# A change to a kernel

A Trainium2 kernel in raw Bass. Each change is traced through the code before it is run; then its result is given, and at the end why.

## The inputs

From the reference program:

~~~python
kernel_name = 'mk_macaron_d1_jaxref_r4_09c233'
~~~

The reference program's inputs, by name, type and shape:

~~~text
L0_attn_hidden: float32 [2, 4096, 256]
L0_attn_Wq: float32 [256, 256]
L0_attn_Wk: float32 [256, 256]
L0_attn_Wv: float32 [256, 256]
L0_attn_conv_q: float32 [256, 4]
L0_attn_conv_k: float32 [256, 4]
L0_attn_conv_v: float32 [256, 4]
L0_attn_Wb: float32 [16, 256]
L0_attn_Wa: float32 [16, 256]
L0_attn_A_log: float32 [16]
L0_attn_dt_bias: float32 [16]
L0_attn_Wg: float32 [256, 256]
L0_attn_norm_w: float32 [16]
L0_attn_Wo: float32 [256, 256]
L0_ffn_W_r: float32 [256, 256]
L0_ffn_W_k: float32 [256, 256]
L0_ffn_W_v: float32 [256, 256]
L0_ffn_mu_r: float32 [256]
L0_ffn_mu_k: float32 [256]
~~~

## The kernel

This version passes the check below. Parts that the changes do not touch are left out, as marked.

~~~python
from contextlib import ExitStack
import numpy as np
import concourse.bass as bass
from concourse import mybir
F32 = mybir.dt.float32
ACT = mybir.ActivationFunctionType
ALU = mybir.AluOpType
AX_X = mybir.AxisListType.X
B, SEQ, H, NH = 2, 4096, 256, 16
D = H // NH
C = 16
KC = 4
P = 128
TG = 128
GROUPS = SEQ // TG
M = H // P
HB = B * TG
COLS = M * HB
PACKS = COLS // C
NCH = TG // C
# ... lines 21 to 36 stand in the diff
            return ctx.enter_context(nc.sbuf_tensor(name, shape, dt))
        def sem(name):
            return ctx.enter_context(nc.semaphore(name))
        w = {n: sb(f"w_{n}", [P, M, H]) for n in wts}
# ... lines 41 to 45 left out
        normw, eps5, eps6, eps_o, one = (headp[:, i:i + 1] for i in range(5))
# ... lines 47 to 50 left out
        msk = sb("msk", [P, 3, C])
# ... lines 52 to 57 stand in the diff
        XN = [sb(f"XN{i}", [P, B * H]) for i in range(3)]
        XT = [sb(f"XT{i}", [P, M * B, 1 + TG]) for i in range(2)]
        YT = sb("YT", [P, M, B, CT + TG])
        Y3 = YT[:].rearrange("p m b t -> p (m b) t")
        XK = [sb(f"XK{i}", [P, COLS]) for i in range(2)]
        XR = [sb(f"XR{i}", [P, COLS]) for i in range(2)]
        KA, R = XK, XR
        CV = [sb(f"CV{i}", [P, COLS]) for i in range(3)]
        SK = sb("SK", [P, COLS])
# ... lines 67 to 79 stand in the diff
        TZ = sb("TZ", [P, 2, 2, C, C])
# ... lines 81 to 90 stand in the diff
        st = sb("st", [P, 3, B, 6])
# ... lines 92 to 102 left out
        eg = sb("eg", [P, PACKS])
        eg4 = sb("eg4", [P, PACKS, HT])
        ps = ctx.enter_context(nc.psum_tensor("ps", [P, 8 * BANK], F32))
        def bank(i):
            return ps[:, i * BANK:(i + 1) * BANK]
        names = ("first_in ffn_in mix_in x_in out_stored zeroed setup_act xt1_ps yt_ps xt3_ps k1_ps r1_ps v1_ps k3_ps r3_ps v3_ps "
                 "q_ps k_ps v_ps g_ps ssk_ps oss_ps wo_ps eq_ps d_ps hal1 hal3 haly rstd1 rstd2 rstd3 "
# ... lines 110 to 116 stand in the diff
            return bass.AP(tensor=ap.tensor, offset=ap.offset, ap=[list(ap.ap[0])] + [list(d) for d in dims])
        def packs(ap2):
            return ap2.rearrange("p (k c) -> p k c", c=C)
        def along(ap2, n=C):
            return vw(ap2, list(ap2.ap[1]), [0, n])
        def over_packs(ap2):
            return vw(ap2, [0, PACKS], list(ap2.ap[1]))
        x_v = x.rearrange("b (g p) c -> g p b c", p=P)
        o_v = out.rearrange("b (g p) c -> g p b c", p=P)
        class Steps:
            def __init__(self, eng, semaphore):
                self.eng, self.sem, self.k = eng, semaphore, 0
            def done(self, ins):
                ins.then_inc(self.sem, 1)
                self.k += 1
# ... lines 132 to 135 left out
        def on(segment, g, *args):
            if 0 <= g < GROUPS:
                segment(g, *args)
# ... lines 139 to 176 left out
        def _(pe):
            mm = nc.tensor.matmul
# ... lines 179 to 205 left out
            def pairs(o, n, stat, pk, mov, **flags):
                t = stat.shape[2] * C
                for q in range(P // t):
                    rows = slice(q * t, (q + 1) * t)
                    last = mm(ps[rows, o:o + n], stat[rows, pk].rearrange("p s c -> p (s c)"), mov[rows], **flags)
                return last
# ... lines 212 to 220 left out
            def t_product(g, q):
                if q == 0:
                    pe.wait_ge(s["tp"], g + 1)
                pe.wait_ge(s["gram_used"], 4 * g + q // 2 + 1)
# ... lines 225 to 231 left out
                bk = PS["t0"] if q < 4 else PS["t1"]
                for pk in range(q * RING // 2, (q + 1) * RING // 2):
                    last = pairs(bk * BANK + pk % C * U, U, T2, pk, GK[:, pk, C:], start=True, stop=True)
# ... lines 235 to 259 stand in the diff
                pe.wait_ge(s["th1"], g + 1)
# ... lines 261 to 282 stand in the diff
                    pe.wait_ge(s["mix_in"], 16 * (len(MIX_IN) + 7))
# ... lines 284 to 289 left out
                if g >= 2:
                    pe.wait_ge(s["mt"], 4 * g - 6)
# ... lines 292 to 306 left out
            def q_proj(g):
# ... lines 308 to 314 left out
                conv_cols((PS["qc0"], PS["qc1"]), w["q"])
                for b in range(B):
                    for k in range(M):
# ... lines 318 to 344 stand in the diff
                if g >= 3:
                    pe.wait_ge(s["relu3"], g - 2)
                for ub in range(M * B):
                    o, c0 = PS["eq"] * BANK + ub * P, (ub % B) * NH * C + ub // B * P
# ... lines 349 to 372 left out
            def gram0(g):
# ... lines 374 to 377 left out
                for i in range(RING):
                    pk = 0 * RING + i
# ... lines 380 to 394 left out
            def gram1(g):
# ... lines 396 to 400 left out
                for i in range(RING):
                    pk = 1 * RING + i
                    last = pairs(PS["gr1"] * BANK + i * 3 * C, 3 * C, K4, pk, KQI[g % 2][:, :, pk * C:(pk + 1) * C], start=True, stop=True)
                last.then_inc(s["gram_ps"], 1)
            def gram2(g):
                pe.wait_ge(s["k_slots"], 4 * g + 4)
                pe.wait_ge(s["silu_q"], g + 1)
                for i in range(RING):
                    pk = 2 * RING + i
                    last = pairs(PS["gr2"] * BANK + i * 3 * C, 3 * C, K4, pk, KQI[g % 2][:, :, pk * C:(pk + 1) * C], start=True, stop=True)
                last.then_inc(s["gram_ps"], 1)
            def gram3(g):
                pe.wait_ge(s["k_slots"], 4 * g + 4)
                pe.wait_ge(s["silu_q"], g + 1)
                for i in range(RING):
                    pk = 3 * RING + i
# ... lines 417 to 427 left out
            def ffn3_r(g):
                pe.wait_ge(s["xr3"], g + 1)
                if g < GROUPS - 4:
                    pe.wait_ge(s["x1"], g + 5)
                if g == GROUPS - 4:
                    pe.wait_ge(s["z"], g + 4)
# ... lines 434 to 455 stand in the diff
                pe.wait_ge(s["yt"], g + 1)
                if g:
                    pe.wait_ge(s["gram_used"], 4 * g - 2)
# ... lines 459 to 480 left out
            for step in range(GROUPS + 5):
# ... lines 482 to 494 left out
                on(d_product1, step - 3)
# ... lines 496 to 541 stand in the diff
            af = nc.scalar.activation
            own = Steps(act, s["act_step"])
            def root(u, signal):
                own.done(af(lnv[:, u], mv[:, u, :, 1], ACT.Ln, bias=eps5))
                own.settle()
                af(rstd[:, u], lnv[:, u], ACT.Exp, scale=-0.5).then_inc(signal, 1)
            def in_slots(dst, src, signal):
                for i in range(dst.shape[2]):
                    col = slot4[:, i:i + 1] if dst.shape[2] == HT else slot[:, i:i + 1]
                    af(dst[:, :, i, :], packs(src), ACT.Copy, scale=col).then_inc(signal, 1)
# ... lines 552 to 572 left out
            def k_slots(g):
# ... lines 574 to 603 left out
            def exp_d(g):
                act.wait_ge(s["d_ps"], g + 1)
                if g:
                    act.wait_ge(s["gram_used"], 4 * g)
                    act.wait_ge(s["em"], g)
                af(E[:], bank(PS["dd"]), ACT.Exp).then_inc(s["e"], 1)
# ... lines 610 to 616 stand in the diff
            def norm3(g):
# ... lines 618 to 623 left out
            def relu1(g):
# ... lines 625 to 627 left out
                af(KA[0][:], bank(PS["k1"]), ACT.Relu).then_inc(s["relu1"], 1)
            def xt3(g):
                act.wait_ge(s["hal3"], g + 1)
                act.wait_ge(s["xt3_ps"], g + 1)
                nc.scalar.copy(XT[1][:, :, 1:], bank(PS["xt3"]).rearrange("p (a t) -> p a t", t=TG)).then_inc(s["xt3"], 1)
            def silu_q(g):
# ... lines 634 to 640 stand in the diff
                af(CV[2][:], CV[2][:], ACT.Silu).then_inc(s["silu_v"], 1)
            def square_q(g):
# ... lines 643 to 645 left out
                af(SQ[g % 3][:], KQI[g % 2][:, 1, :], ACT.Square, scale=Q_IN_EPS).then_inc(s["sq_q"], 1)
            def silu_k(g):
                act.wait_ge(s["ck"], CT * M * (g + 1))
                af(CV[1][:], CV[1][:], ACT.Silu).then_inc(s["silu_k"], 1)
            def gate(g):
                act.wait_ge(s["g_ps"], g + 1)
                if g >= 4:
                    act.wait_ge(s["ot"], g - 3)
                af(GS[g % NGS][:], bank(PS["g"]), ACT.Silu).then_inc(s["gs"], 1)
            def tanh1(g):
                act.wait_ge(s["r1_ps"], g + 1)
# ... lines 657 to 667 stand in the diff
                    act.wait_ge(s["x3"], g)
                af(R[1][:], bank(PS["r3"]), ACT.Tanh, scale=0.5).then_inc(s["th3"], 1)
# ... lines 670 to 705 left out
            def halo_y(g):
# ... lines 707 to 712 left out
                nc.scalar.copy(Y3[:, :, 0:CT], Y3[:, :, TG:TG + CT]).then_inc(s["haly"], 1)
            def tap_v(g):
                act.wait_ge(s["v_ps"], g + 1)
                if g:
                    act.wait_ge(s["vt"], g)
                d4 = CV[2][:].rearrange("p (m b t) -> p m b t", m=M, b=B)
                for m in range(M):
                    o = (PS["vc0"], PS["vc1"])[m] * BANK
                    src = ps[:, o:o + B * (CT + TG)].rearrange("p (b t) -> p b t", b=B)[:, :, 0:TG]
# ... lines 722 to 731 stand in the diff
                own.settle()
                af(RK[:], RK[:], ACT.Exp, scale=-0.5).then_inc(s["rnk"], 1)
            def o_root(g):
                act.wait_ge(s["oss_ps"], g + 1)
# ... lines 736 to 766 stand in the diff
# ... lines 767 to 790 left out
            for step in range(GROUPS + 5):
# ... lines 792 to 816 left out
# ... lines 817 to 832 stand in the diff
# ... lines 833 to 835 left out
        def _(pool):
            tt = nc.gpsimd.tensor_tensor
            def g_ident(g):
# ... lines 839 to 845 stand in the diff
            def square3(g):
                pool.wait_ge(s["relu3"], g + 1)
                tt(KA[1][:], KA[1][:], KA[1][:], ALU.mult).then_inc(s["ka3"], 1)
            def o_sum(g):
                pool.wait_ge(s["osq"], g + 1)
                pool.wait_ge(s["sq_q"], g + 1)
                tt(OSQ[:], OSQ[:], SQ[g % 3][:], ALU.add).then_inc(s["o_sum"], 1)
            def gate_norm(g):
                pool.wait_ge(s["ro"], g + 1)
                pool.wait_ge(s["gs"], g + 1)
                if g:
                    pool.wait_ge(s["ot"], g)
                tt(GS[g % NGS][:], GS[g % NGS][:], RO[:], ALU.mult).then_inc(s["rg"], 1)
            def q_decayed(g):
# ... lines 860 to 867 stand in the diff
                    pool.wait_ge(s["stat1"], g)
                tt(packs(LD[:]), along(cz[:, BH:2 * BH]), over_packs(diag), ALU.mult).then_inc(s["ld"], 1)
            def stat0(g):
# ... lines 871 to 873 left out
                tt(packs(ST[:]), packs(GB[:]), vw(after_j, [0, BH], [1, C]), ALU.mult).then_inc(s["stat0"], 1)
            def stat1(g):
                pool.wait_ge(s["stat0"], g + 1)
                pool.wait_ge(s["ld"], g + 1)
                tt(ST[:], ST[:], LD[:], ALU.subtract).then_inc(s["stat1"], 1)
# ... lines 879 to 887 left out
            def g_diag(g):
# ... lines 889 to 891 left out
                tt(packs(GD[:]), packs(EQ[:]), over_packs(diag), ALU.mult).then_inc(s["gd"], 1)
            nc.gpsimd.memset(TZ[:], 0.0).then_inc(s["zeroed"], 1)
            pool.wait_ge(s["zeroed"], N_ZERO)
            for step in range(GROUPS + 4):
# ... lines 896 to 902 left out
# ... lines 903 to 910 stand in the diff
            own = Steps(ve, s["vec_step"])
            def chained(ins):
                own.done(ins)
# ... lines 914 to 931 left out
            def mix(f, kind, dst, signal):
                diff = XR[f][:].rearrange("p (a t) -> p a t", t=TG)
                d3 = dst[:].rearrange("p (a t) -> p a t", t=TG)
                for m in range(M):
                    rows = slice(m * B, (m + 1) * B)
# ... lines 937 to 956 left out
            def solve_mul(g, j):
# ... lines 958 to 963 left out
                tt(pr, a_j, t_j, ALU.mult).then_inc(s["sol"], 1)
            def solve_sub(g, j):
# ... lines 966 to 980 stand in the diff
                    ve.wait_ge(s["t_ps"], 8 * g)
                nc.vector.transpose(vw(T2[:], [C, 2], [1, C], [U, PACKS]),
                                    vw(TZ[:], [2 * C * C, 2], [1, C], [C, U])).then_inc(s["tp"], 1)
            def conv_v(g):
                ve.wait_ge(s["tapv"], g + 1)
# ... lines 986 to 991 left out
            def k_normed(g):
                ve.wait_ge(s["rnk"], g + 1)
                ve.wait_ge(s["silu_k"], g + 1)
                if g >= 2:
                    ve.wait_ge(s["k_slots"], 4 * g - 4)
                    ve.wait_ge(s["gram_ps"], 4 * g - 4)
                tt(KQI[g % 2][:, 0, :], CV[1][:], RK[:], ALU.mult).then_inc(s["khat"], 1)
            def x3(g):
# ... lines 1000 to 1004 left out
                chained(stt(R[1][:], R[1][:], 1.0, bank(PS["v3"]), ALU.add, ALU.mult))
                stt(xf, R[1][:], 0.25, xf, ALU.mult, ALU.add).then_inc(s["x3"], 1)
            def o_norm(g):
# ... lines 1008 to 1014 stand in the diff
                    ve.wait_ge(s["xn2"], g)
                stt(nmr[:, 1], mv[:, 1, :, 0], -1.0, rstd[:, 1], ALU.mult, ALU.mult).then_inc(s["nm2"], 1)
            def soft_low(g):
# ... lines 1018 to 1021 left out
                stt(cz[:], uz[:], -1.0, ez[:], ALU.add, ALU.subtract).then_inc(s["sp"], 1)
            def soft_part(g):
                ve.wait_ge(s["sp"], 5 * g + 1)
                tt(cz[:], cz[:], ru[:], ALU.mult).then_inc(s["sp"], 1)
            def soft_log(g):
                ve.wait_ge(s["sp"], 5 * g + 2)
                tt(cz[:], lu[:], cz[:], ALU.subtract).then_inc(s["sp"], 1)
            def soft_max(g):
                ve.wait_ge(s["sp"], 5 * g + 3)
                stt(cz[:], Z[:], 0.0, cz[:], ALU.max, ALU.add).then_inc(s["sp"], 1)
            def d_out0(g):
                ve.wait_ge(s["kd_ps"], 4 * g + 1)
# ... lines 1034 to 1044 stand in the diff
            def stats1(g):
# ... lines 1046 to 1049 left out
            def d_out1(g):
                ve.wait_ge(s["mt"], 4 * g + 1)
                ve.wait_ge(s["kd_ps"], 4 * g + 2)
# ... lines 1053 to 1063 stand in the diff
                    ve.wait_ge(s["xn1"], g)
                stt(nmr[:, 0], mv[:, 0, :, 0], -1.0, rstd[:, 0], ALU.mult, ALU.mult).then_inc(s["nm1"], 1)
            def d_out2(g):
                ve.wait_ge(s["mt"], 4 * g + 2)
                ve.wait_ge(s["kd_ps"], 4 * g + 3)
# ... lines 1069 to 1090 stand in the diff
                xf = X[g % NX][:].rearrange("p b c -> p (b c)")
                tt(xf, xf, bank(PS["wo"]), ALU.add).then_inc(s["x2"], 1)
# ... lines 1093 to 1112 left out
            def gates_in(g):
# ... lines 1114 to 1118 left out
                tt(vw(Z[:, 0:BH], [NH, B], [1, NH]), vw(ps[:, o:o + B * 2 * NH], [2 * NH, B], [1, NH]),
                   vw(dt_b, [NH, B], [1, NH]), ALU.add).then_inc(s["z_a"], 1)
                ts(vw(Z[:, BH:2 * BH], [NH, B], [1, NH]), vw(ps[:, o + NH:o + B * 2 * NH], [2 * NH, B], [1, NH]), -1.0, None,
                   ALU.mult).then_inc(s["z"], 1)
            def conv_q(g):
                ve.wait_ge(s["tapq"], g + 1)
                conv(g, 0, (PS["qc0"], PS["qc1"]), s["cq"])
            def g_reduce(g):
                ve.wait_ge(s["gd"], g + 1)
# ... lines 1128 to 1134 stand in the diff
                    ve.wait_ge(s["xn3"], g)
                stt(nmr[:, 2], mv[:, 2, :, 0], -1.0, rstd[:, 2], ALU.mult, ALU.mult).then_inc(s["nm3"], 1)
# ... lines 1137 to 1139 left out
            def mix_k3(g):
                ve.wait_ge(s["xt3"], g + 1)
                if g:
                    ve.wait_ge(s["v3_ps"], g)
                    ve.wait_ge(s["x3"], g)
# ... lines 1145 to 1148 left out
            def gram0(g):
# ... lines 1150 to 1158 left out
                rows = slice(0 * RING, 1 * RING)
# ... lines 1160 to 1170 left out
            def gram1(g):
# ... lines 1172 to 1181 left out
                rows = slice(1 * RING, 2 * RING)
# ... lines 1183 to 1187 left out
            def gram2(g):
# ... lines 1189 to 1198 left out
                rows = slice(2 * RING, 3 * RING)
# ... lines 1200 to 1204 left out
            def gram3(g):
# ... lines 1206 to 1215 left out
                rows = slice(3 * RING, 4 * RING)
# ... lines 1217 to 1221 left out
            def a_turn(g):
# ... lines 1223 to 1226 left out
                nc.vector.transpose(vw(A4[:], [2 * C, C], [1, 2 * C]), vw(GK[:], [1, C], [3 * C, PACKS])).then_inc(s["a4"], 1)
            def x1(g):
# ... lines 1229 to 1232 left out
                xf = X[g % NX][:].rearrange("p b c -> p (b c)")
                chained(stt(R[0][:], R[0][:], 1.0, bank(PS["v1"]), ALU.add, ALU.mult))
# ... lines 1235 to 1249 stand in the diff
            nc.vector.memset(prod[:], 0.0).then_inc(s["zeroed"], 1)
            ve.wait_ge(s["first_in"], 16 * 3)
# ... lines 1252 to 1263 stand in the diff
                on(solve_mul, step - 3, 4)
# ... lines 1265 to 1278 left out
                on(solve_mul, step - 3, 10)
# ... lines 1280 to 1285 stand in the diff
                on(solve_sub, step - 3, 12)
# ... lines 1287 to 1293 left out
                on(solve_sub, step - 3, 14)
# ... lines 1295 to 1303 stand in the diff
                on(d_out3, step - 3)
                on(o_norm, step - 4)
                on(conv_k, step - 1)
                on(chain, step - 3, 0)
                on(x2, step - 4)
# ... lines 1309 to 1314 stand in the diff
                on(gram1, step - 2)
                on(gram2, step - 2)
                on(chain, step - 3, 2)
                on(gram3, step - 2)
                on(shift3, step - 4)
                on(gates_in, step - 1)
# ... lines 1321 to 1326 stand in the diff
                on(solve_sub, step - 2, 0)
N_ZERO = 2
EPS_O, EPS_QK = 1e-5, 1e-6
# ... lines 1330 to 1333 left out
def kernel(**inputs):
    import concourse.bacc as _bacc
    from concourse.bass_utils import run_bass_kernel_spmd as _run
    a = {n: np.asarray(v) for n, v in inputs.items()}
    p, c = np.arange(P)[:, None], np.arange(C)[None, :]
# ... lines 1339 to 1345 stand in the diff
    arrays["wT_ab"] = np.ascontiguousarray(np.concatenate([a["L0_attn_Wa"], a["L0_attn_Wb"]]).T)
    arrays["mu"] = np.ascontiguousarray(np.stack([halves(a["L0_ffn_mu_r"]), halves(a["L0_ffn_mu_k"])], 1))
    conv_v = a["L0_attn_conv_v"][by_half]
    arrays["convw"] = np.ascontiguousarray(np.stack(
        [halves(v) for v in (a["L0_attn_conv_q"], a["L0_attn_conv_k"], conv_v)], 1))
    arrays["headp"] = np.ascontiguousarray(np.concatenate([
        np.tile(a["L0_attn_norm_w"], HP)[:, None], np.full((P, 1), 1e-5), np.full((P, 1), 1e-6), np.full((P, 1), EPS_O * D * EPS_QK),
        np.ones((P, 1)),
        np.tile(a["L0_attn_A_log"], (P, B)), np.tile(a["L0_attn_dt_bias"], (P, B))], 1).astype(np.float32))
    arrays["consts"] = np.ascontiguousarray(np.concatenate([
# ... lines 1356 to 1362 stand in the diff
    ap = {n: nc.dram_tensor(f"in_{n}", v.shape, mybir.dt.from_np(v.dtype), kind="ExternalInput").ap()
          for n, v in arrays.items()}
    out = nc.dram_tensor("out_x", (B, SEQ, H), F32, kind="ExternalOutput").ap()
# ... lines 1366 to 1369 left out
~~~

## The check

Each version is built for the chip and then run in the instruction-level simulator with its race detector on. The run must end, and the outputs must be finite and agree with the reference within bounds. A version can fail by a data race, a semaphore race, a deadlock, NaN or inf, wrong values, a read of memory that it has not written, or a refusal by the build. The simulator fills memory that was never written with NaN and refuses most reads of bytes that still belong to an earlier tile.

## Change 1, to the kernel above

~~~diff
--- before.py
+++ after.py
@@ -21,16 +21,16 @@
 HP = P // C
 BANK = 512
 CT = KC - 1
-NX, NGS, NVT = 8, 4, 3
+NX, NGS = 8, 4
 RING = 8
 U = 2 * C
 HT = 4
-PAIR = U + 2 + HT
+PAIR = U + 2 + 2 * HT + HT * C + U
 AB0 = 320
 SOL = 2 * (C - 1)
 PS = {"xt1": 5, "yt": 1, "xt3": 5, "r1": 1, "k1": 4, "v1": 2, "r3": 2, "k3": 5, "v3": 3, "wo": 3, "g": 4, "dd": 5,
-      "eq": 5, "ssk": 0, "oss": 4, "o": 3, "gr0": 3, "d0": 6, "gr1": 0, "d1": 4, "gr2": 4, "d2": 6, "gr3": 1,
-      "d3": 5, "t0": 6, "t1": 0, "kc0": 0, "kc1": 4, "qc0": 2, "qc1": 6, "vc0": 0, "vc1": 5, "b": 7}
+      "eq": 5, "ssk": 0, "oss": 4, "gr0": 3, "d0": 6, "gr1": 0, "d1": 4, "gr2": 4, "d2": 6, "gr3": 1,
+      "d3": 5, "t0": 6, "t1": 0, "kc0": 0, "kc1": 4, "qc0": 2, "qc1": 6, "vc0": 0, "vc1": 5, "ch": 7}
 def macaron_kernel(nc, x, wts, ffn_mu, convw, wab, hp, consts, blocks, out):
     with ExitStack() as ctx:
         def sb(name, shape, dt=F32):
@@ -52,6 +52,9 @@
         after_j, upto_i, diag = msk[:, 0, :], msk[:, 1, :], msk[:, 2, :]
         pair = sb("pair", [P, PAIR])
         diag2, slot, slot4 = pair[:, 0:U], pair[:, U:U + 2], pair[:, U + 2:U + 2 + HT]
+        minus4 = pair[:, U + 2 + HT:U + 2 + 2 * HT]
+        beside4 = pair[:, U + 2 + 2 * HT:U + 2 + 2 * HT + HT * C]
+        state_rows = pair[:, U + 2 + 2 * HT + HT * C:PAIR].bitcast(mybir.dt.uint32)
         t_one = sb("t_one", [P, COLS])
         X = [sb(f"X{i}", [P, B, H]) for i in range(NX)]
         GS = [sb(f"GS{i}", [P, COLS]) for i in range(NGS)]
@@ -67,13 +70,15 @@
         RK = SK
         SQ = [sb(f"SQ{i}", [P, COLS]) for i in range(3)]
         KQI = [sb(f"KQI{i}", [P, 3, COLS]) for i in range(2)]
-        VT = [sb(f"VT{i}", [P, COLS]) for i in range(NVT)]
+        MV = [sb(f"MV{i}", [P, PACKS, 2, C]) for i in range(2)]
+        none = sb("none", [P, U])
         E = sb("E", [P, COLS])
         EQ = sb("EQ", [P, COLS])
         ST = sb("ST", [P, COLS])
         GD = sb("GD", [P, COLS])
-        GQ = sb("GQ", [P, PACKS, 3 * C])
-        MQ = [sb(f"MQ{i}", [P, PACKS, 3 * C]) for i in range(2)]
+        QE = sb("QE", [P, COLS])
+        GZ = sb("GZ", [P, PACKS, 2 * U])
+        Z2 = [sb(f"Z2{i}", [P, PACKS, 2 * U]) for i in range(2)]
         GK = sb("GK", [P, PACKS, 3 * C])
         A4 = sb("A4", [P, COLS])
         LD = sb("LD", [P, COLS])
@@ -81,10 +86,9 @@
         prod = sb("prod", [P, 2 * 64])
         T2 = sb("T2", [P, PACKS, 2, C])
         K4, KD4 = (sb(n, [P, PACKS, HT, C]) for n in ("K4", "KD4"))
-        S2 = sb("S2", [P, PACKS, 2, C])
-        V2 = sb("V2", [P, PACKS, 2, C])
-        WP = [sb(f"WP{i}", [P, PACKS, 3 * C]) for i in range(2)]
-        SA = [sb(f"SA{i}", [P, COLS]) for i in range(2)]
+        WP = sb("WP", [P, PACKS, 2 * U])
+        OB = sb("OB", [P, PACKS, U])
+        OM = sb("OM", [P, COLS])
         OSQ = sb("OSQ", [P, COLS])
         RO = OSQ
         OT = sb("OT", [P, COLS])
@@ -110,7 +114,7 @@
                  "xt1 xt3 yt relu1 relu3 th1 th3 silu_q silu_k silu_v gs sq_q sq_k rnk ez eq e osq ro "
                  "ld stat0 stat1 gd em gi qp t_one_in ka1 ka3 rg stats1 stats2 stats3 xn1 xn2 xn3 nm1 nm2 nm3 xk1 xr1 xk3 "
                  "xr3 x1 x2 x3 z_a z cq ck cv vt khat o_sum sp gb_wide eg a4 sol tp ot tapq tapk "
-                 "tapv gram_ps gram_used t_ps wp kd_ps mt b_ps o_ps ch_ps ch_s k_slots v_slots s_slots act_step "
+                 "tapv gram_ps gram_used kdi t_ps wp kd_ps mt v2 ch_ps ch_s ob om_first om k_slots qe act_step "
                  "vec_step").split()
         s = {n: sem(n) for n in names}
         def vw(ap, *dims):
@@ -235,25 +239,26 @@
                 last.then_inc(s["t_ps"], 1)
             def d_product0(g):
                 pe.wait_ge(s["wp"], 2 * g + 1)
-                pe.wait_ge(s["gram_used"], 4 * g + 4)
+                pe.wait_ge(s["kdi"], g + 1)
                 for i in range(RING):
                     pk = 0 * RING + i
-                    last = pairs(PS["d0"] * BANK + i * 3 * C, 3 * C, KD4, pk, WP[g % 2][:, pk], start=True, stop=True)
+                    last = pairs(PS["d0"] * BANK + i * 2 * U, 2 * U, KD4, pk, WP[:, pk], start=True, stop=True)
                 last.then_inc(s["kd_ps"], 1)
             def d_product1(g):
                 pe.wait_ge(s["wp"], 2 * g + 1)
-                pe.wait_ge(s["gram_used"], 4 * g + 4)
+                pe.wait_ge(s["kdi"], g + 1)
                 if g:
                     pe.wait_ge(s["ro"], g)
                 if g < 1:
                     pe.wait_ge(s["gs"], g + 2)
                 for i in range(RING):
                     pk = 1 * RING + i
-                    last = pairs(PS["d1"] * BANK + i * 3 * C, 3 * C, KD4, pk, WP[g % 2][:, pk], start=True, stop=True)
+                    last = pairs(PS["d1"] * BANK + i * 2 * U, 2 * U, KD4, pk, WP[:, pk], start=True, stop=True)
                 last.then_inc(s["kd_ps"], 1)
             def wo(g):
                 pe.wait_ge(s["ot"], g + 1)
-                pe.wait_ge(s["osq"], g + 1)
+                if g >= 2:
+                    pe.wait_ge(s["x3"], g - 1)
                 rows_out(PS["wo"], w["o"], OT, s["wo_ps"])
             def turn2(g):
                 pe.wait_ge(s["xn2"], g + 1)
@@ -261,22 +266,22 @@
                 turn(PS["yt"], XN[1], s["yt_ps"])
             def d_product2(g):
                 pe.wait_ge(s["wp"], 2 * g + 2)
-                pe.wait_ge(s["gram_used"], 4 * g + 4)
+                pe.wait_ge(s["kdi"], g + 1)
                 pe.wait_ge(s["mt"], 4 * g + 1)
                 for i in range(RING):
                     pk = 2 * RING + i
-                    last = pairs(PS["d2"] * BANK + i * 3 * C, 3 * C, KD4, pk, WP[g % 2][:, pk], start=True, stop=True)
+                    last = pairs(PS["d2"] * BANK + i * 2 * U, 2 * U, KD4, pk, WP[:, pk], start=True, stop=True)
                 last.then_inc(s["kd_ps"], 1)
             def d_product3(g):
                 pe.wait_ge(s["wp"], 2 * g + 2)
-                pe.wait_ge(s["gram_used"], 4 * g + 4)
+                pe.wait_ge(s["kdi"], g + 1)
                 if g < GROUPS - 1:
                     pe.wait_ge(s["e"], g + 2)
                 if g >= GROUPS - 1:
                     pe.wait_ge(s["relu3"], g - 1)
                 for i in range(RING):
                     pk = 3 * RING + i
-                    last = pairs(PS["d3"] * BANK + i * 3 * C, 3 * C, KD4, pk, WP[g % 2][:, pk], start=True, stop=True)
+                    last = pairs(PS["d3"] * BANK + i * 2 * U, 2 * U, KD4, pk, WP[:, pk], start=True, stop=True)
                 last.then_inc(s["kd_ps"], 1)
             def k_proj(g):
                 if g == 0:
@@ -318,27 +323,21 @@
                         o = PS["qc0"] * BANK + AB0 + b * 2 * NH
                         last = mm(ps[:, o:o + 2 * NH], YT[:, k, b, CT:], w_ab[:, k, :], start=(k == 0), stop=(k == M - 1))
                 last.then_inc(s["q_ps"], 1)
-            def b_product(g, n):
-                if n == 0:
-                    pe.wait_ge(s["wp"], 2 * g + 2)
-                    pe.wait_ge(s["vt"], g + 1)
-                if g or n:
-                    pe.wait_ge(s["ch_s"], NCH * g + n)
-                w2 = WP[g % 2][:, :, 0:U].rearrange("p k (s c) -> p k s c", s=2)
-                for ub in range(M * B):
-                    pk = ub * NCH + n
-                    last = pairs(PS["b"] * BANK + (n * M * B + ub) * D, D, w2, pk, VT[g % NVT][:, pk * C:(pk + 1) * C],
-                                 start=(n == 0 and ub == 0), stop=False, skip_group_check=True)
-                last.then_inc(s["b_ps"], 1)
             def chain(g, n):
                 if n == 0:
                     pe.wait_ge(s["mt"], 4 * g + 4)
-                pe.wait_ge(s["ch_s"], NCH * g + n)
-                m2 = MQ[g % 2][:, :, 0:U].rearrange("p k (s c) -> p k s c", s=2)
+                    pe.wait_ge(s["v2"], g + 1)
+                pe.wait_ge(s["ch_s"], NCH * g + n + 1)
+                if g or n >= 2:
+                    pe.wait_ge(s["ob"], 4 * g + n // 2)
                 for ub in range(M * B):
                     pk = ub * NCH + n
-                    last = pairs(PS["b"] * BANK + (n * M * B + ub) * D, D, m2, pk, SA[g % 2][:, pk * D:(pk + 1) * D],
-                                 start=False, stop=True, skip_group_check=True)
+                    for ab in range(2):
+                        o = PS["ch"] * BANK + n % 4 * M * B * U + (ub * 2 + ab) * C
+                        for q in range(P // U):
+                            rows = slice(q * U, (q + 1) * U)
+                            last = mm(ps[rows, o:o + C], Z2[g % 2][rows, pk, ab * U:(ab + 1) * U], MV[g % 2][rows, pk, ab, :],
+                                      start=True, stop=True)
                 last.then_inc(s["ch_ps"], 1)
             def decay_sums(g):
                 pe.wait_ge(s["gb_wide"], g + 1)
@@ -434,22 +433,6 @@
                 if g >= GROUPS - 3:
                     pe.wait_ge(s["th3"], g)
                 rows_out(PS["r3"], w["r_ffn"], XR[1], s["r3_ps"])
-            def o_product(g, h):
-                if h == 0:
-                    pe.wait_ge(s["s_slots"], 2 * g + 2)
-                    pe.wait_ge(s["v_slots"], 2 * g + 2)
-                    pe.wait_ge(s["mt"], 4 * g + 4)
-                if h == 0:
-                    if g >= 2:
-                        pe.wait_ge(s["x3"], g - 1)
-                part = range(h * PACKS // 8, (h + 1) * PACKS // 8)
-                for pk in part:
-                    pairs(PS["o"] * BANK + pk * C, C, S2, pk, MQ[g % 2][:, pk, U:], start=(pk == 0), stop=False,
-                          skip_group_check=True)
-                for pk in part:
-                    last = pairs(PS["o"] * BANK + pk * C, C, V2, pk, WP[g % 2][:, pk, U:], start=False, stop=True,
-                                 skip_group_check=True)
-                last.then_inc(s["o_ps"], 1)
             def v_proj(g):
                 if g == 0:
                     pe.wait_ge(s["mix_in"], 16 * (len(MIX_IN) + 7))
@@ -496,46 +479,30 @@
                 on(d_product2, step - 3)
                 on(d_product3, step - 3)
                 on(k_proj, step - 1)
-                on(b_product, step - 3, 0)
                 on(chain, step - 3, 0)
                 on(turn1, step)
                 on(wo, step - 4)
                 on(q_proj, step - 1)
-                on(b_product, step - 3, 1)
                 on(chain, step - 3, 1)
                 on(gram0, step - 2)
                 on(gram1, step - 2)
                 on(gram2, step - 2)
                 on(gram3, step - 2)
-                on(b_product, step - 3, 2)
                 on(chain, step - 3, 2)
                 on(ffn3_v, step - 5)
-                on(b_product, step - 3, 3)
                 on(chain, step - 3, 3)
                 on(v_proj, step - 1)
-                on(b_product, step - 3, 4)
                 on(chain, step - 3, 4)
                 on(ffn1_k, step)
-                on(b_product, step - 3, 5)
                 on(chain, step - 3, 5)
                 on(ffn1_r, step)
-                on(b_product, step - 3, 6)
                 on(chain, step - 3, 6)
                 on(turn3, step - 4)
-                on(b_product, step - 3, 7)
                 on(chain, step - 3, 7)
                 on(gate, step - 1)
-                on(o_product, step - 3, 0)
-                on(o_product, step - 3, 1)
                 on(ffn1_v, step)
-                on(o_product, step - 3, 2)
-                on(o_product, step - 3, 3)
                 on(k_squares, step - 1)
-                on(o_product, step - 3, 4)
-                on(o_product, step - 3, 5)
                 on(ffn3_k, step - 4)
-                on(o_product, step - 3, 6)
-                on(o_product, step - 3, 7)
                 on(t_product, step - 2, 0)
         @block.scalar
         def _(act):
@@ -610,7 +577,7 @@
             def exp_q(g):
                 act.wait_ge(s["eq_ps"], g + 1)
                 if g:
-                    act.wait_ge(s["qp"], g)
+                    act.wait_ge(s["qe"], g)
                     act.wait_ge(s["gi"], g)
                     act.wait_ge(s["gd"], g)
                 af(EQ[:], bank(PS["eq"]), ACT.Exp).then_inc(s["eq"], 1)
@@ -634,7 +601,7 @@
                 act.wait_ge(s["cq"], CT * M * (g + 1))
                 if g >= 2:
                     act.wait_ge(s["gram_ps"], 4 * g - 4)
-                    act.wait_ge(s["qp"], g - 1)
+                    act.wait_ge(s["qe"], g - 1)
                 af(KQI[g % 2][:, 1, :], CV[0][:], ACT.Silu).then_inc(s["silu_q"], 1)
             def silu_v(g):
                 act.wait_ge(s["cv"], CT * M * (g + 1))
@@ -657,11 +624,6 @@
                 if g:
                     act.wait_ge(s["x1"], g)
                 af(R[0][:], bank(PS["r1"]), ACT.Tanh, scale=0.5).then_inc(s["th1"], 1)
-            def s_slots(g):
-                act.wait_ge(s["ch_s"], 8 * g + 7)
-                if g:
-                    act.wait_ge(s["o_ps"], 8 * g)
-                in_slots(S2, SA[g % 2][:], s["s_slots"])
             def tanh3(g):
                 act.wait_ge(s["r3_ps"], g + 1)
                 if g:
@@ -722,10 +684,10 @@
                     last = af(d4[:, m], src, ACT.Copy, scale=cw[:, 2, m, 0:1])
                 last.then_inc(s["tapv"], 1)
             def o_square(g):
-                act.wait_ge(s["o_ps"], 8 * g + 8)
+                act.wait_ge(s["om"], g + 1)
                 if g:
                     act.wait_ge(s["ot"], g)
-                af(OSQ[:], bank(PS["o"]), ACT.Square).then_inc(s["osq"], 1)
+                af(OSQ[:], OM[:], ACT.Square).then_inc(s["osq"], 1)
             def k_root(g):
                 act.wait_ge(s["ssk_ps"], g + 1)
                 own.done(af(RK[:], bank(PS["ssk"]), ACT.Ln, bias=eps6))
@@ -736,31 +698,27 @@
                 own.done(af(RO[:], bank(PS["oss"]), ACT.Ln, bias=eps_o, scale=1.0 / D))
                 own.settle()
                 af(RO[:], RO[:], ACT.Exp, scale=-0.5).then_inc(s["ro"], 1)
-            def v_slots(g):
-                act.wait_ge(s["vt"], g + 1)
-                if g:
-                    act.wait_ge(s["o_ps"], 8 * g)
-                in_slots(V2, VT[g % NVT][:], s["v_slots"])
             def t_out0(g):
                 act.wait_ge(s["t_ps"], 8 * g + 4)
-                if g >= 2:
-                    act.wait_ge(s["o_ps"], 8 * g - 8)
-                    act.wait_ge(s["b_ps"], 8 * g - 8)
+                if g:
+                    act.wait_ge(s["kd_ps"], 4 * g)
                 rows = slice(0 * C, 1 * C)
-                src = bank(PS["t0"]).rearrange("p (k c) -> p k c", c=U)
-                for h in range(2):
-                    own.done(af(WP[g % 2][:, rows, h * C:(h + 1) * C], src[:, :, C:U], ACT.Copy, scale=slot[:, h:h + 1]))
-                nc.scalar.copy(WP[g % 2][:, rows, U:], src[:, :, 0:C]).then_inc(s["wp"], 1)
+                src = bank(PS["t0"])
+                own.done(af(WP[:, rows, 0:U], vw(src[:, C:], [U, C], [-C, 2], [1, C]), ACT.Copy, scale=slot[:, 0:1]))
+                af(WP[:, rows, U:], src.rearrange("p (k c) -> p k c", c=U), ACT.Copy, scale=slot[:, 1:2]).then_inc(s["wp"], 1)
             def t_out1(g):
                 act.wait_ge(s["t_ps"], 8 * g + 8)
-                if g >= 2:
-                    act.wait_ge(s["o_ps"], 8 * g - 8)
-                    act.wait_ge(s["b_ps"], 8 * g - 8)
+                if g:
+                    act.wait_ge(s["kd_ps"], 4 * g)
                 rows = slice(1 * C, 2 * C)
-                src = bank(PS["t1"]).rearrange("p (k c) -> p k c", c=U)
-                for h in range(2):
-                    own.done(af(WP[g % 2][:, rows, h * C:(h + 1) * C], src[:, :, C:U], ACT.Copy, scale=slot[:, h:h + 1]))
-                nc.scalar.copy(WP[g % 2][:, rows, U:], src[:, :, 0:C]).then_inc(s["wp"], 1)
+                src = bank(PS["t1"])
+                own.done(af(WP[:, rows, 0:U], vw(src[:, C:], [U, C], [-C, 2], [1, C]), ACT.Copy, scale=slot[:, 0:1]))
+                af(WP[:, rows, U:], src.rearrange("p (k c) -> p k c", c=U), ACT.Copy, scale=slot[:, 1:2]).then_inc(s["wp"], 1)
+            def o_first(g):
+                act.wait_ge(s["ob"], 4 * g + 4)
+                if g:
+                    act.wait_ge(s["ot"], g)
+                af(packs(OM[:]), OB[:, :, C:], ACT.Copy, scale=slot[:, 0:1]).then_inc(s["om_first"], 1)
             def rstd2(g):
                 act.wait_ge(s["stats2"], g + 1)
                 if g:
@@ -817,16 +775,15 @@
                 on(soft_exp, step - 1)
                 on(norm3, step - 4)
                 on(tap_v, step - 1)
-                on(v_slots, step - 3)
                 on(halo3, step - 4)
                 on(relu1, step)
-                on(s_slots, step - 3)
                 on(xt3, step - 4)
                 silu_set()
                 on(gate, step - 1)
                 on(silu_q, step - 1)
                 on(tanh1, step)
                 on(square_k, step - 1)
+                on(o_first, step - 3)
                 ln_exp_set()
                 on(rstd2, step)
                 on(gates_wide, step - 1)
@@ -839,7 +796,8 @@
                 pool.wait_ge(s["eq"], g + 1)
                 if g:
                     pool.wait_ge(s["mt"], 4 * g)
-                tt(GQ[:, :, 0:U], over_packs(diag2), vw(EQ[:, C - 1:], [C, PACKS], [0, U]), ALU.mult).then_inc(s["gi"], 1)
+                tt(vw(GZ[:], [2 * U, PACKS], [3 * C, 2], [1, C]), vw(diag2, [0, PACKS], [C, 2], [1, C]),
+                   vw(EQ[:, C - 1:], [C, PACKS], [0, 2], [0, C]), ALU.mult).then_inc(s["gi"], 1)
             def square1(g):
                 pool.wait_ge(s["relu1"], g + 1)
                 tt(KA[0][:], KA[0][:], KA[0][:], ALU.mult).then_inc(s["ka1"], 1)
@@ -860,8 +818,21 @@
                 pool.wait_ge(s["eq"], g + 1)
                 pool.wait_ge(s["silu_q"], g + 1)
                 if g:
+                    pool.wait_ge(s["qp"], g)
+                tt(QE[:], KQI[g % 2][:, 1, :], EQ[:], ALU.mult).then_inc(s["qe"], 1)
+            def q_slots(g):
+                pool.wait_ge(s["qe"], g + 1)
+                if g:
                     pool.wait_ge(s["mt"], 4 * g)
-                tt(GQ[:, :, U:], packs(KQI[g % 2][:, 1, :]), packs(EQ[:]), ALU.mult).then_inc(s["qp"], 1)
+                tt(vw(GZ[:, :, C:], [2 * U, PACKS], [C, 2], [1, C]), vw(QE[:], [C, PACKS], [0, 2], [1, C]),
+                   vw(slot, [0, PACKS], [1, 2], [0, C]), ALU.mult).then_inc(s["qp"], 1)
+            def k_beside(g):
+                pool.wait_ge(s["gram_used"], 4 * g + 4)
+                dst = KD4[:].rearrange("p k s c -> p k (s c)")
+                tt(dst, dst, over_packs(beside4), ALU.add).then_inc(s["kdi"], 1)
+            def v_both(g):
+                pool.wait_ge(s["vt"], g + 1)
+                nc.gpsimd.tensor_copy(MV[g % 2][:, :, 1, :], MV[g % 2][:, :, 0, :]).then_inc(s["v2"], 1)
             def beta_diag(g):
                 pool.wait_ge(s["sp"], 5 * g + 5)
                 if g:
@@ -903,8 +874,11 @@
                 on(gate_norm, step - 3)
                 on(g_ident, step - 1)
                 on(q_decayed, step - 1)
+                on(q_slots, step - 1)
                 on(square3, step - 4)
                 on(e_mask, step - 1)
+                on(v_both, step - 1)
+                on(k_beside, step - 1)
         @block.vector
         def _(ve):
             tt, ts, stt = nc.vector.tensor_tensor, nc.vector.tensor_scalar, nc.vector.scalar_tensor_tensor
@@ -966,15 +940,31 @@
                 ve.wait_ge(s["sol"], SOL * g + 2 * j + 1)
                 a_j, t_j, t_i, pr = solve_views(j)
                 tt(t_i, t_i, pr, ALU.subtract).then_inc(s["sol"], 1)
+            def state_rows_of(buffer, n):
+                return vw(buffer[:, n], [NCH * U, M * B], [1, U])
+            def no_state():
+                ve.wait_ge(s["v2"], 1)
+                nc.vector.copy_predicated(state_rows_of(MV[0], 0), vw(state_rows, [0, M * B], [1, U]),
+                                          vw(none[:], [0, M * B], [1, U])).then_inc(s["ch_s"], 1)
             def chain(g, n):
                 ve.wait_ge(s["ch_ps"], NCH * g + n + 1)
-                if n == 0 and g >= 2:
-                    ve.wait_ge(s["s_slots"], 2 * g - 2)
-                if n == NCH - 1 and g:
-                    ve.wait_ge(s["s_slots"], 2 * g)
-                dst, m = (SA[g % 2], n + 1) if n < NCH - 1 else (SA[(g + 1) % 2], 0)
-                src = ps[:, PS["b"] * BANK + n * M * B * D:PS["b"] * BANK + (n + 1) * M * B * D]
-                nc.vector.tensor_copy(vw(dst[:, m * D:], [TG, M * B], [1, D]), vw(src, [D, M * B], [1, D])).then_inc(s["ch_s"], 1)
+                if n == NCH - 1 and g < GROUPS - 1:
+                    ve.wait_ge(s["v2"], g + 2)
+                dst, m = (MV[g % 2], n + 1) if n < NCH - 1 else (MV[(g + 1) % 2], 0)
+                src = ps[:, PS["ch"] * BANK + n % 4 * M * B * U:PS["ch"] * BANK + (n % 4 + 1) * M * B * U]
+                nc.vector.copy_predicated(state_rows_of(dst, m), vw(state_rows, [0, M * B], [1, U]),
+                                          vw(src, [U, M * B], [1, U])).then_inc(s["ch_s"], 1)
+            def o_turn(g, t):
+                ve.wait_ge(s["ch_ps"], NCH * g + 2 * t + 2)
+                if t == 0 and g:
+                    ve.wait_ge(s["om"], g)
+                src = ps[:, PS["ch"] * BANK + t % 2 * 2 * M * B * U:PS["ch"] * BANK + (t % 2 + 1) * 2 * M * B * U]
+                nc.vector.transpose(vw(OB[:, 2 * t], [U, 2], [NCH * U, M * B], [1, U]),
+                                    vw(src, [M * B * U, 2], [U, M * B], [1, U])).then_inc(s["ob"], 1)
+            def o_merge(g):
+                ve.wait_ge(s["om_first"], g + 1)
+                ve.wait_ge(s["ob"], 4 * g + 4)
+                stt(packs(OM[:]), OB[:, :, 0:C], slot[:, 1:2], packs(OM[:]), ALU.mult, ALU.add).then_inc(s["om"], 1)
             def t_turn(g):
                 ve.wait_ge(s["sol"], SOL * g + SOL)
                 if g:
@@ -1008,7 +998,7 @@
                 ve.wait_ge(s["rg"], g + 1)
                 if g:
                     ve.wait_ge(s["wo_ps"], g)
-                stt(OT[:], bank(PS["o"]), normw, GS[g % NGS][:], ALU.mult, ALU.mult).then_inc(s["ot"], 1)
+                stt(OT[:], OM[:], normw, GS[g % NGS][:], ALU.mult, ALU.mult).then_inc(s["ot"], 1)
             def shift2(g):
                 ve.wait_ge(s["rstd2"], g + 1)
                 if g:
@@ -1034,11 +1024,10 @@
                 ve.wait_ge(s["gi"], g + 1)
                 ve.wait_ge(s["qp"], g + 1)
                 if g >= 2:
-                    ve.wait_ge(s["o_ps"], 8 * g - 8)
                     ve.wait_ge(s["ch_ps"], 8 * g - 8)
                 rows = slice(0 * RING, 1 * RING)
-                src = bank(PS["d0"])[:, 0:RING * 3 * C].rearrange("p (k c) -> p k c", c=3 * C)
-                tt(MQ[g % 2][:, rows], GQ[:, rows], src, ALU.subtract).then_inc(s["mt"], 1)
+                src = bank(PS["d0"]).rearrange("p (k c) -> p k c", c=2 * U)
+                tt(Z2[g % 2][:, rows], GZ[:, rows], src, ALU.add).then_inc(s["mt"], 1)
             def gates(g):
                 ve.wait_ge(s["sp"], 5 * g + 4)
                 tt(cz[:, 0:BH], cz[:, 0:BH], neg_a[:], ALU.mult).then_inc(s["sp"], 1)
@@ -1053,11 +1042,10 @@
                 ve.wait_ge(s["gi"], g + 1)
                 ve.wait_ge(s["qp"], g + 1)
                 if g >= 2:
-                    ve.wait_ge(s["o_ps"], 8 * g - 8)
                     ve.wait_ge(s["ch_ps"], 8 * g - 8)
                 rows = slice(1 * RING, 2 * RING)
-                src = bank(PS["d1"])[:, 0:RING * 3 * C].rearrange("p (k c) -> p k c", c=3 * C)
-                tt(MQ[g % 2][:, rows], GQ[:, rows], src, ALU.subtract).then_inc(s["mt"], 1)
+                src = bank(PS["d1"]).rearrange("p (k c) -> p k c", c=2 * U)
+                tt(Z2[g % 2][:, rows], GZ[:, rows], src, ALU.add).then_inc(s["mt"], 1)
             def shift1(g):
                 ve.wait_ge(s["rstd1"], g + 1)
                 if g:
@@ -1069,22 +1057,20 @@
                 ve.wait_ge(s["gi"], g + 1)
                 ve.wait_ge(s["qp"], g + 1)
                 if g >= 2:
-                    ve.wait_ge(s["o_ps"], 8 * g - 8)
                     ve.wait_ge(s["ch_ps"], 8 * g - 8)
                 rows = slice(2 * RING, 3 * RING)
-                src = bank(PS["d2"])[:, 0:RING * 3 * C].rearrange("p (k c) -> p k c", c=3 * C)
-                tt(MQ[g % 2][:, rows], GQ[:, rows], src, ALU.subtract).then_inc(s["mt"], 1)
+                src = bank(PS["d2"]).rearrange("p (k c) -> p k c", c=2 * U)
+                tt(Z2[g % 2][:, rows], GZ[:, rows], src, ALU.add).then_inc(s["mt"], 1)
             def d_out3(g):
                 ve.wait_ge(s["mt"], 4 * g + 3)
                 ve.wait_ge(s["kd_ps"], 4 * g + 4)
                 ve.wait_ge(s["gi"], g + 1)
                 ve.wait_ge(s["qp"], g + 1)
                 if g >= 2:
-                    ve.wait_ge(s["o_ps"], 8 * g - 8)
                     ve.wait_ge(s["ch_ps"], 8 * g - 8)
                 rows = slice(3 * RING, 4 * RING)
-                src = bank(PS["d3"])[:, 0:RING * 3 * C].rearrange("p (k c) -> p k c", c=3 * C)
-                tt(MQ[g % 2][:, rows], GQ[:, rows], src, ALU.subtract).then_inc(s["mt"], 1)
+                src = bank(PS["d3"]).rearrange("p (k c) -> p k c", c=2 * U)
+                tt(Z2[g % 2][:, rows], GZ[:, rows], src, ALU.add).then_inc(s["mt"], 1)
             def x2(g):
                 ve.wait_ge(s["wo_ps"], g + 1)
                 ve.wait_ge(s["x1"], g + 1)
@@ -1128,7 +1114,7 @@
                 if g:
                     ve.wait_ge(s["gram_used"], 4 * g)
                 chained(nc.vector.tensor_reduce(eg[:], packs(GD[:]), AX_X, ALU.add))
-                tt(eg4[:], along(eg[:], HT), over_packs(slot4[:]), ALU.mult).then_inc(s["eg"], 1)
+                tt(eg4[:], along(eg[:], HT), over_packs(minus4), ALU.mult).then_inc(s["eg"], 1)
             def shift3(g):
                 ve.wait_ge(s["rstd3"], g + 1)
                 if g:
@@ -1235,15 +1221,14 @@
                 stt(xf, R[0][:], 0.25, xf, ALU.mult, ALU.add).then_inc(s["x1"], 1)
             def v_turn(g):
                 ve.wait_ge(s["silu_v"], g + 1)
-                if g >= 3:
-                    ve.wait_ge(s["v_slots"], 2 * g - 4)
-                    ve.wait_ge(s["b_ps"], 8 * g - 16)
-                nc.vector.transpose(vw(VT[g % NVT][:], [C, B * NCH], [HB, M], [1, C]),
+                if g >= 2:
+                    ve.wait_ge(s["ch_ps"], NCH * g - NCH)
+                nc.vector.transpose(vw(MV[g % 2][:], [U, B * NCH], [B * NCH * U, M], [1, C]),
                                     vw(CV[2][:], [C, B * NCH], [HB, 2], [1, C])).then_inc(s["vt"], 1)
             for i in range(2):
                 own.done(nc.vector.memset(XT[i][:, :, TG:], 0.0))
             own.done(nc.vector.memset(Y3[:, :, TG:], 0.0))
-            own.done(nc.vector.memset(SA[0][:], 0.0))
+            own.done(nc.vector.memset(none[:], 0.0))
             own.settle()
             ve.wait_ge(s["setup_act"], 1)
             chained(ts(neg_a[:], neg_a[:], -1.0, None, ALU.mult))
@@ -1252,12 +1237,15 @@
             ve.wait_ge(s["zeroed"], N_ZERO)
             for step in range(GROUPS + 5):
                 on(chain, step - 4, 5)
+                on(o_turn, step - 4, 2)
                 on(conv_v, step - 2)
                 on(solve_mul, step - 3, 1)
                 on(chain, step - 4, 6)
                 on(solve_sub, step - 3, 1)
                 on(solve_mul, step - 3, 2)
                 on(solve_sub, step - 3, 2)
+                on(chain, step - 4, 7)
+                on(o_turn, step - 4, 3)
                 on(solve_mul, step - 3, 3)
                 on(soft_low, step - 2)
                 on(solve_sub, step - 3, 3)
@@ -1280,6 +1268,7 @@
                 on(x1, step - 1)
                 on(solve_sub, step - 3, 10)
                 on(stats2, step - 1)
+                on(o_merge, step - 4)
                 on(solve_mul, step - 3, 11)
                 on(solve_sub, step - 3, 11)
                 on(solve_mul, step - 3, 12)
@@ -1295,9 +1284,10 @@
                 on(t_turn, step - 3)
                 on(stats1, step)
                 on(k_normed, step - 2)
+                if step == 3:
+                    no_state()
                 on(d_out0, step - 3)
                 on(shift1, step)
-                on(chain, step - 4, 7)
                 on(d_out1, step - 3)
                 on(g_reduce, step - 2)
                 on(d_out2, step - 3)
@@ -1309,6 +1299,7 @@
                 on(v_turn, step - 2)
                 on(mix_k1, step)
                 on(chain, step - 3, 1)
+                on(o_turn, step - 3, 0)
                 on(stats3, step - 4)
                 on(mix_r1, step)
                 on(gram0, step - 2)
@@ -1321,6 +1312,7 @@
                 on(a_turn, step - 2)
                 on(solve_mul, step - 2, 0)
                 on(chain, step - 3, 3)
+                on(o_turn, step - 3, 1)
                 on(conv_q, step - 1)
                 on(chain, step - 3, 4)
                 on(x3, step - 5)
@@ -1339,7 +1331,7 @@
     t = np.arange(P)[None, :]
     cols = np.arange(COLS)[None, :]
     halves = lambda v: np.stack([v[:P], v[P:]], 1)
-    by_half = np.arange(H).reshape(M, HP // 2, 2, D).transpose(2, 1, 0, 3).reshape(H)
+    by_half = np.arange(H).reshape(M, HP // 2, 2, D)[:, :, ::-1].transpose(2, 1, 0, 3).reshape(H)
     arrays = {"x": np.ascontiguousarray(a["L0_attn_hidden"])}
     for n, full in WEIGHTS.items():
         arrays[f"wT_{n}"] = np.ascontiguousarray(a[full][by_half].T if n == "v" else a[full].T)
@@ -1356,7 +1348,9 @@
         np.eye(P), p // C == t // C, (p // C == t // C) & (p % C <= t % C),
         p % C > c, c >= p % C, c == p % C,
         p % (2 * C) == np.arange(2 * C)[None, :], (p // C) % 2 == np.arange(2)[None, :],
-        (p // C) % HT == np.arange(HT)[None, :]], 1).astype(np.float32))
+        (p // C) % HT == np.arange(HT)[None, :], -1.0 * ((p // C) % HT == np.arange(HT)[None, :]),
+        ((p // C) % HT == (np.arange(HT * C)[None, :] // C) ^ 1) & (p % C == np.arange(HT * C)[None, :] % C),
+        (p // C) % 2 == np.arange(U)[None, :] // C], 1).astype(np.float32))
     arrays["blocks"] = np.ascontiguousarray(np.concatenate([
         np.broadcast_to((cols // C) % C == cols % C, (P, COLS)), cols % C == p % C], 1).astype(np.float32))
     nc = _bacc.Bacc("TRN2", target_bir_lowering=False, num_devices=1)
~~~

### Trace

1. Hunks, in order.
 - Constants: `NVT`, bank "o" and bank "b" go, "ch" is bank 7, `PAIR` grows to 32+2+8+64+32 = 138.
 - Buffers: `VT, GQ, MQ, S2, V2, SA` and one `WP` go; `MV, none, QE, GZ, Z2, OB, OM` come.
 - Semaphores: `b_ps, o_ps, v_slots, s_slots` go; `kdi, v2, ob, om_first, om, qe` come.
 - PE: d products are 64 wide per pack, `b_product` and `o_product` go, `chain` is rewritten, and `wo` takes an `x3` wait.
 - ACT: `s_slots` and `v_slots` go, `t_out` writes the new `WP`, `o_square` reads `OM`, and `o_first` is new.
 - Pool: `g_ident` and `q_decayed` change; `q_slots`, `k_beside` and `v_both` are new.
 - Vector: `no_state`, `o_turn` and `o_merge` are new; `chain` uses `copy_predicated`, `d_out` adds, `eg4` uses `minus4`, `v_turn` fills `MV`, and chain 7 moves earlier.
 - Host: `by_half` swaps each head pair, and `consts` gains three tables.

2. Space. Removed: 6144+6144+12288+4096+4096+12288+4096 = 49152 bytes per partition. Added: 8192+128+2048+8192+16384+8192+4096+2048 = 49280, plus 416 for `pair`. Growth is 544 bytes. Too many buffers are left out to form a total.

3. Do the new `pair` columns match `consts`? The appended tables are 4, 64 and 32 wide, as the slices are. `state_rows` is a uint32 view of 0.0/1.0, so its nonzero pattern serves as a mask.

4. Algebra of `Z2`. Per pack, `g_ident` writes columns 0-15 and 48-63 (step 3C), and `q_slots` writes 16-31 and 32-47. All 64 are covered and nothing overlaps. `t_out` puts (state, q) masked by slot 0 in `WP` 0-31, and (q, state) masked by slot 1 in 32-63. With `minus4`, `KD4` holds the negated keys. `beside4` has `(p // C) % HT == col // C ^ 1`, so the product's rows in the neighbour slot receive the plain `WP` rows. For the even head: slot 0 rows hold decay·I − kᵀW and decayed q − kᵀW, while slot 1 rows hold W. Old `GQ - src` plus `w2ᵀV` is the same sum. Where `KD4` takes `eg4` is left out.

5. Is the other operand in the matching rows? After `v_turn`, the row slot is the half index s, and `[:, :, ::-1]` makes that half hold head 1−s. Slot 1 rows thus carry v of the even head and slot 0 rows v of the odd head. `v_both` copies this to the second column block. `state_rows` overwrites slot 0 rows of block 0 and slot 1 rows of block 1, exactly the state rows. Weights and `conv_v` share `by_half`. The layout closes.

6. Is the output recovered? A chain product puts the even head's state in slot 0 rows and its output in slot 1 rows; the odd head is reversed. `o_turn` transposes 32×32: even-head rows find their output in `OB[:, :, C:]`, odd-head rows in `OB[:, :, 0:C]`. `o_first` scales the former by `slot[:, 0:1]`, and `o_merge` adds the latter by `slot[:, 1:2]`. Correct.

7. Chain counts. `no_state` gives `ch_s` = 1, and PE `chain(0,0)` waits for 1. Vector chain 0 makes 2, and `chain(0,1)` waits for 2. For g=1, n=0 the wait is 9 = 1+8. At g=31, n=7 it is 256, and 1 + 255 increments precede it. Consistent.

8. Can PE write bank 7 while Vector reads it? The Trainium skill's PSUM page makes any such overlap a collision whatever the columns. `chain(g,2)` waits `ob` ≥ 4g+1, so `o_turn(g,0)` is finished; n=4 waits 4g+2; n=0 of the next group waits 4g. For odd n, `o_turn` still waits for that product through `ch_ps`. State copies are covered by `ch_s`. Closed.

9. Is the state written before v lands, or erased by v? `chain(g,7)` waits `v2` ≥ g+2, so `v_both(g+1)` precedes its write into the next `MV`. Lower n follow the PE wait `v2` ≥ g+1. `no_state` waits `v2` ≥ 1. Reuse: `v_turn(2)` waits `ch_ps` ≥ 8, all products of group 0. At g=17 it waits 128, products through group 15. Closed.

10. `WP` is now single. `t_out0(g)` waits `kd_ps` ≥ 4g, all four products of g−1. Its first activation carries only `act_step`, and the second carries `wp`; the Trainium skill gives ScalarE's queue as strict FIFO, with completion updates on the instruction. `Z2[g % 2]` waits `ch_ps` ≥ 8g−8. `GZ` waits `mt` ≥ 4g. `QE` waits `qp` ≥ g, and `silu_q` and `exp_q` moved to `qe`. Closed.

11. `KD4` is modified by `k_beside` after `gram_used` 4g+4, and the products wait `kdi`. Rewriting for g+1 happens in Vector's step g+3, after `d_out3(g)` waited `kd_ps` ≥ 4g+4. Ordered.

12. `OM` and `OB`. `o_turn(g,0)` waits `om` ≥ g, and `o_first(g)` waits `ot` ≥ g, which follows `o_norm(g-1)` and, through `rg`, `ro` and `osq`, its square. `o_norm(g)` waits `rg`, which follows `om`. Closed.

13. Bank 3 without `o`. `wo(g)` waits `ot` ≥ g+1, after Vector's earlier gram reads, and `x3` ≥ g−1, the last v3 read of g−2. For g=0 and 1 no v3 has yet been written. Closed.

14. Deadlock through `o_merge`. Pool step p holds `gate_norm(p-3)`, which needs `o_merge(p-3)` in Vector step p+1. Before that merge Vector needs `x1(p)`, hence `ffn1_v(p)` and `square1(p)`. The old `o_product` parts after `ffn1_v` already forced `square1(p)` before `gate_norm`. `o_first(p-3)` on ACT needs chain 7 and `o_turn(3)`, which wait on `conv_v` (its `tap_v` is earlier on ACT) and PE chain 7, placed before `gate`. `rstd2(p)` waits `stats2(p)`, which Vector places before the merge. No cycle shows.

15. Deadlock through Pool's tail. `v_both(p-1)` and `k_beside(p-1)` wait for Vector step p+1. There `d_out(p-2)` needs `gi` and `qp` of Pool step p−1, and `o_norm(p-3)` needs Pool step p. `e_mask(p-1)` stands before the tail. `g_diag`'s place is left out; the verdict cannot rest on it.

16. Operands. Pool reads SBUF only. `copy_predicated` and `o_turn` each have one PSUM tensor, within the one-PSUM-input rule. Chain matmuls sit on matching 32-row and 32-column tiles in separate quadrants, each complete in itself. In `t_out`, `vw(src[:, C:], [U, C], [-C, 2], [1, C])` stays between offsets 0 and 511. Its shape is [16, 2, 16] against an output of [16, 32]: equal counts, different dims. The Trainium skill does not say whether the builder wants equal shapes; this remains open.

17. Weighing. No printed line yields a race, a cycle or a wrong sum. The riskiest new access is PE's bank 7 write beside `o_turn`, closed by `pe.wait_ge(s["ob"], 4 * g + n // 2)`. The remaining doubts are the reshaped activation input and Pool's unseen order. The forecast is a pass.

Verdict before the run: it passes the check (chance of passing: 73 in 100).

### Result

The version passed the check. It also gave the right result on a Trainium2 chip.

## Why change 1 passed

A near version failed with a data race:

~~~text
PsumBankConflict: PSUM bank conflict (core 0): PE WRITE(ps) and the earlier DVE READ(ps) both use PSUM bank 7, partitions 0-31, and nothing orders them: the earlier instruction is DVE instruction #181 and engine PE is only synchronized with DVE instructions through #180.
Prior Instruction I-28388 : DVE StreamTranspose wait:S[ch_ps]>=2 out=[dt.float32@OB_set:[[1024, 128], [32, 2], [256, 4], [1, 32]]] in=[dt.float32@ps_set+3584:[[4096, 128], [1, 256]]]  update:S[ob]++1
[cut]
~~~

From that version to this one:

~~~diff
--- before.py
+++ after.py
@@ -329,6 +329,6 @@
                     pe.wait_ge(s["v2"], g + 1)
                 pe.wait_ge(s["ch_s"], NCH * g + n + 1)
-                if g or n >= 4:
-                    pe.wait_ge(s["ob"], 4 * g + n // 2 - 1)
+                if g or n >= 2:
+                    pe.wait_ge(s["ob"], 4 * g + n // 2)
                 for ub in range(M * B):
                     pk = ub * NCH + n
~~~

The riskiest place is bank 7, where PE writes four rotating regions while Vector reads. `M * B * U` is 4·32 = 128 columns, so four products fill the 512-column bank. `o_turn(g, 0)` reads columns 0–255.

Column reuse starts only at n=4, but the rule is by bank. The Trainium skill's PSUM page says two engines on one bank and quadrant collide even at disjoint columns, and the message names bank 7, partitions 0-31.

What orders the two is `pe.wait_ge(s["ob"], 4 * g + n // 2)` under `if g or n >= 2`. Product 2 waits for one transpose, product 4 for two, and the next group's product 0 for all four. `ch_s` covers the state copies.

The near version waited one transpose less, and not at all below n=4 in group 0. Its message shows a transpose that waits `S[ch_ps]>=2` and reads 256 columns from `ps_set+3584` (7·512): `o_turn(0, 0)`. The PE write is not named; it is likely `chain(0, 2)`, at columns 256–383. That product had only `ch_s` ≥ 3, met by Vector's `chain(0, 1)`, likely #180. The transpose behind it, #181, was unordered.

The trace in hindsight. The forecast was right. Step 8 decided it: it applied the bank rule "whatever the columns" and found the `ob` wait that the near version weakens.

Step 2's "plus 416 for `pair`" and "Growth is 544 bytes" do not follow from the printed shapes; they fit only if each tensor's row is padded to a multiple of 32 bytes (152 to 160, 552 to 576), which step 2 does not state. `PAIR` goes from 38 to 138, which is 100 floats or 400 bytes; 49280 − 49152 = 128, so growth without padding is 528 bytes. Nothing rested on it. Step 8 also slips in "n=0 of the next group waits 4g": counted from the same g, that wait is 4g+4, all four transposes of group g; its conclusion stands.

Step 4 relied on the unprinted write of `KD4` from `eg4`. Step 15 left `g_diag`'s place open, and step 16 the [16, 2, 16] input against a [16, 32] output. The pass settles all three for this build: values agree, no deadlock occurred, and the builder took the shapes. The chip run gave the right result too. The near version on a chip: not run.

To carry over. When a change makes one PSUM bank a ring of column regions written by PE and read by Vector, check that each PE write waits for every earlier Vector read of that bank, not merely for the read of the columns it reuses.
